# A change to a kernel

A Trainium2 kernel in raw Bass. Each change is traced through the code before it is run; then its result is given, and at the end why.

## The inputs

The reference program's inputs, by name, type and shape:

~~~text
L0_attn_x: float32 [2, 1024, 512]
L0_attn_Wqkv: float32 [512, 384]
L0_attn_bqkv: float32 [384]
L0_attn_Wo: float32 [128, 512]
L0_attn_bo: float32 [512]
L0_ffn_gate_qweight: int32 [64, 1376]
L0_ffn_gate_scales: float32 [4, 1376]
L0_ffn_gate_qzeros: int32 [4, 172]
L0_ffn_gate_g_idx: int32 [512]
L0_ffn_up_qweight: int32 [64, 1376]
L0_ffn_up_scales: float32 [4, 1376]
L0_ffn_up_qzeros: int32 [4, 172]
L0_ffn_up_g_idx: int32 [512]
L0_ffn_down_qweight: int32 [172, 512]
L0_ffn_down_scales: float32 [10, 512]
L0_ffn_down_qzeros: int32 [10, 64]
L0_ffn_down_g_idx: int32 [1376]
~~~

## The kernel

This version passes the check below. Parts that the changes do not touch are left out, as marked.

~~~python
from contextlib import ExitStack
import numpy as np
import concourse.bass as bass
from concourse import mybir
F32 = mybir.dt.float32
F32R = mybir.dt.float32r
BF16 = mybir.dt.bfloat16
I32 = mybir.dt.int32
ALU = mybir.AluOpType
ACT = mybir.ActivationFunctionType
AX_X = mybir.AxisListType.X
P = 128
TOKENS, HID, INTER = 2048, 512, 1376
PACK, BITS, GROUP = 8, 4, 128
ROWS = 512
RT = ROWS // P
KT = HID // P
NT = -(-INTER // P)
GK, GD = HID // GROUP, INTER // GROUP
HEAD = HID // 4
SEQ = 1024
QT = SEQ // P
# ... lines 23 to 25 left out
A11, A12, S1, S2, S3, A22, S4 = range(7)
A21 = 7
# ... lines 28 to 35 left out
D_COLS = D_TILES * P
D_FROM = INTER - D_COLS
TURN_HALVES = tuple((what, kt) for what in (A11, A12, A21, A22) for kt in range(2))
# ... lines 39 to 45 stand in the diff
def width(i):
    return min(P, INTER - i * P)
def macaron(nc, x, w_qkv, b_qkv, w_o, b_o, packed, scales, zeros, g_idx, ident, shifts, groups, out):
    ctx = ExitStack()
    with ctx:
# ... lines 51 to 68 left out
        blk = place("blk", [P, 7, 2, 2, ROWS], F32R)
# ... lines 70 to 106 left out
        blk_f = place("blk_f", [P, 7, 2, 2, ROWS], F32, blk_at)
# ... lines 108 to 148 left out
        bo = place("bo", [P, HID], F32, blk_at + (S4 * 4 + 1) * ROWS * 4)
        over_ring = placer(ring_at, h2_at)
        qT = over_ring("qT", [P, 2, SEQ], F32R)
# ... lines 152 to 170 left out
        def down_bank(q, half, r):
            if q == 0 and half:
                return (3, 2, 0, 1)[r]
# ... lines 174 to 180 stand in the diff
        Q_BANK, K_BANK, V_BANK, VT_BANK = (5, 1), (6, 4), (4, 0), (7, 0)
        QKV_ORDER = ((2, 0, 1), (1, 2, 0))
        wsaved = nc.dram_tensor("wsaved", [NT, P, 7, 4 * P], F32, kind="Internal").ap()
# ... lines 184 to 200 left out
        s_silu, s_rhi, s_whi, s_th13, s_th24, s_p1, s_g1, s_g2, s_hhi, s_x21, s_xhi, s_shi = (
            sem(n) for n in ("s_silu", "s_rhi", "s_whi", "s_th13", "s_th24", "s_p1", "s_g1", "s_g2", "s_hhi", "s_x21", "s_xhi", "s_shi"))
        s_ahi, s_qhi, s_qkvhi, s_exp, s_phi, s_ohi, s_out = (
            sem(n) for n in ("s_ahi", "s_qhi", "s_qkvhi", "s_exp", "s_phi", "s_ohi", "s_out"))
        s_unp, s_int, s_wf, s_tab, s_oh, s_h, s_rlo, s_t13, s_tlo13 = (
            sem(n) for n in ("s_unp", "s_int", "s_wf", "s_tab", "s_oh", "s_h", "s_rlo", "s_t13", "s_tlo13"))
        s_u2, s_u3, s_c22, s_c21, s_u1, s_h1, s_hlo, s_sum, s_bn, s_var, s_nmr, s_half, s_xsum, s_xlo, s_slo34 = (
            sem(n) for n in ("s_u2", "s_u3", "s_c22", "s_c21", "s_u1", "s_h1", "s_hlo", "s_sum", "s_bn", "s_var", "s_nmr", "s_half",
                             "s_xsum", "s_xlo", "s_slo34"))
        s_alo, s_qkvlo, s_max, s_nmx, s_plo, s_olo, s_rinv, s_last = (
            sem(n) for n in ("s_alo", "s_qkvlo", "s_max", "s_nmx", "s_plo", "s_olo", "s_rinv", "s_last"))
        s_cst, s_cut, s_ohd, s_rstd, s_wlo, s_t24, s_tlo24, s_h2, s_slo12, s_qlo, s_xb, s_att = (
            sem(n) for n in ("s_cst", "s_cut", "s_ohd", "s_rstd", "s_wlo", "s_t24", "s_tlo24", "s_h2", "s_slo12", "s_qlo", "s_xb", "s_att"))
        s_ln = [sem(f"s_ln{t}") for t in range(12)]
        def f32(ap):
            return ap.bitcast(F32)
# ... lines 217 to 222 left out
        def turned(q, what, kt):
            return (0, 8, 32, 40)[q] + (TURN_TILES if q % 2 else TURN_HALVES).index((what, kt)) + 1
        def split(q, what, kt):
            return 6 * (q - 1) + (SPLIT_TILES if q % 2 else SPLIT_HALVES).index((what, kt)) + 1
        def copied(q, kt):
            return 2 * (q - 1) + kt + 1
        def summed(q, what, kt):
            return 8 * (q - 1) + (SUM_TILES if q % 2 else SUM_HALVES).index((what, kt)) + 1
        def summed_lo(q, what, kt):
            mine = [s for s in (LOW_TILES if q % 2 else LOW_HALVES) if (s[0] in (S1, S2)) == (what in (S1, S2))]
            return 4 * (q - 1) + mine.index((what, kt)) + 1
        PLAIN_USES = tuple((half, i) for half in range(2) for i in range(NT))
        USES = tuple((0, i) for i in range(NT - 1)) + ((1, 0), (1, 1), (0, NT - 1)) + tuple((1, i) for i in range(2, NT))
        def use(q, half, i):
            return len(USES) * q + (USES if q else PLAIN_USES).index((half, i))
# ... lines 238 to 254 left out
        T_ORDER = (NT - 1,) + tuple(range(NT - 1))
        def t_blocks(i):
            return t_last[:, :, :, :, :] if i == NT - 1 else plain(i)
        def fp32_t(t, i):
# ... lines 259 to 264 stand in the diff
        def row_tiles(dram, first):
            return dram[first:first + ROWS, :].rearrange("(r p) c -> p r c", p=P)
        def flat(ap, n_cols):
# ... lines 268 to 314 left out
        def _(sp):
# ... lines 316 to 422 left out
            for n in range(NT - 2):
                if n == 0:
                    sp.wait_ge(s_turn, turned(1, A12, 1))
# ... lines 426 to 475 left out
            for q in (2, 3):
                src = stream[TOKENS:2 * TOKENS, :]
                load_residual(2 * q + 4, src, (q % 2) * SEQ)
                for n in range(ordinal(q, 0), ordinal(q, NT)):
                    if n == NT:
                        sp.wait_ge(s_turn, turned(2, A22, 1))
# ... lines 482 to 491 left out
        def _(pe):
# ... lines 493 to 510 left out
            def turn_block(q, what, kt):
                t = {1: 2, 2: 8, 3: 10}[q] + (what in (A21, A22))
                turn_tile(turn_at(q, what, kt), t, kt + (2 if what in (A12, A22) else 0))
            def turn(t, kts):
                for k in kts:
                    turn_tile(TURN_BANK[k], t, k)
# ... lines 517 to 568 left out
            def plain_top():
# ... lines 570 to 597 left out
                pe.wait_ge(s_ln[1], RT)
# ... lines 599 to 616 left out
            def product_1(q, i):
                n = ordinal(q, i)
                pe.wait_ge(d_ring[slot_of(n)][0], 16 * (n // 2 + 1))
                if i == 0:
                    pe.wait_ge(s_xlo, split(q, A11, 1))
                    if q == 2:
                        pe.wait_ge(s_exp, 2 * QT)
                else:
                    pe.wait_ge(s_g1, n)
                product(q, P1, product_bank(q, 0), slot_of(n), i).then_inc(s_P1, 1)
            def product_6(q, i):
                n = ordinal(q, i)
                if i == 0:
                    pe.wait_ge(s_slo12, summed_lo(q, S2, 1))
                    if q == 2:
                        pe.wait_ge(s_xlo, split(q, A22, 1))
# ... lines 633 to 635 left out
            def product_5(q, i):
                n = ordinal(q, i)
                if i == 0:
                    pe.wait_ge(s_slo12, summed_lo(q, S1, 1))
                    pe.wait_ge(s_xlo, split(q, A22, 1))
# ... lines 641 to 643 left out
            def product_2(q, i):
                n = ordinal(q, i)
                if i == 0:
                    pe.wait_ge(s_xlo, split(q, A12, 1))
                pe.wait_ge(s_p1, n + 1)
                product(q, P2, product_bank(q, 0), slot_of(n), i, True).then_inc(s_P2, 1)
            def product_7(q, i):
                n = ordinal(q, i)
                pe.wait_ge(d_ring[slot_of(n)][1], 16 * (n // 2 + 1))
                if i == 0:
                    pe.wait_ge(s_slo34, summed_lo(q, S3, 1))
                pe.wait_ge(s_u2, n + 1)
                product(q, P7, product_bank(q, 1), slot_of(n), i, True).then_inc(s_P7, 1)
            def product_4(q, i):
                n = ordinal(q, i)
                if i == 0:
                    pe.wait_ge(s_xlo, split(q, A22, 1))
                pe.wait_ge(s_u3, n + 1)
                product(q, P4, product_bank(q, 1), slot_of(n), i, True).then_inc(s_P4, 1)
            def product_3(q, i):
                n = ordinal(q, i)
                if i == 0:
                    pe.wait_ge(s_slo34, summed_lo(q, S4, 1))
# ... lines 667 to 687 left out
            def bottom(q):
# ... lines 689 to 693 left out
                for i in range(2, NT):
                    down(q, 1, i)
                    if i == first:
                        pe.wait_ge(s_sum, 2 * RT * q + RT)
                        if q == 1:
                            pe.wait_ge(s_ln[4], RT)
# ... lines 700 to 702 left out
                    if i == second:
                        if q == 1:
                            pe.wait_ge(s_ln[5], RT)
                            pe.wait_ge(s_alo, KT)
# ... lines 707 to 709 left out
            def turn_pair(q, kt):
                t = {1: 2, 3: 10}[q]
                pe.wait_ge(s_ln[t], RT)
                pe.wait_ge(s_ln[t + 1], RT)
                if kt:
                    pe.wait_ge(s_x21, copied(q, 0))
                turn_block(q, A21, kt)
                if kt:
                    pe.wait_ge(s_xlo, split(q, A11, 0))
                turn_block(q, A11, kt)
                if kt:
                    pe.wait_ge(s_xlo, split(q, A22, 0))
                turn_block(q, A22, kt)
                if kt:
                    pe.wait_ge(s_xlo, split(q, A12, 0))
                turn_block(q, A12, kt)
            pe.wait_ge(d_small, 32)
            keep_warm(10)
            for r in range(RT):
                pe.wait_ge(s_ln[0], r + 1)
# ... lines 730 to 745 left out
            def qkv_product(a, j):
                half = a % 2
                src = x_turned(a)
                for k in range(KT):
                    if j == QKV_ORDER[half][0]:
                        pe.wait_ge(s_alo, KT * a + k + 1)
                    mm = passes(ps[:, (Q_BANK, K_BANK, V_BANK)[j][half], :], lambda h: wq[:, h, k, j * HEAD:(j + 1) * HEAD],
                                lambda h: src[:, h, k, :], k == 0, k == KT - 1)
                mm.then_inc(s_qkv, 1)
            def turn_v(a):
                pe.wait_ge(s_qkvhi, 4 * a + (2 if a % 2 else 1))
                for r in range(RT):
                    mm = pe.transpose(ps[:, VT_BANK[a % 2], r * P:(r + 1) * P], vt[:, r * P:(r + 1) * P], idt[:, :])
                mm.then_inc(s_vturn, 1)
            def qkv_first(a):
                if a == 0:
                    pe.wait_ge(s_sum, 4 * RT - 2)
                    pe.wait_ge(s_qlo, KT)
                    qkv_product(a, 2)
                    pe.wait_ge(s_sum, 4 * RT)
                    qkv_product(a, 0)
                qkv_product(a, 1)
                if a:
                    pe.wait_ge(s_out, QT)
                    turn(4 + a + 1, (2, 3))
                turn_v(a)
            def qkv_second(a):
# ... lines 773 to 798 stand in the diff
            def score(b, j):
                m = QT * b + j
                if j >= 2:
                    pe.wait_ge(s_exp, m - 1)
                for half in range(2):
                    mm = passes(ps[:, 4 + 2 * (j % 2) + half, :], lambda h: qT[:, h, j * P:(j + 1) * P],
                                lambda h: kT[:, h, half * 512:(half + 1) * 512], True, True)
                mm.then_inc(s_score, 1)
            def turn_p(b, j):
                m = QT * b + j
                pe.wait_ge(s_exp, m + 1)
                for half in range(2):
                    if j:
                        pe.wait_ge(s_plo, 2 * m + half - 1)
                    for k in range(4):
                        c = half * 4 + k
                        mm = pe.transpose(ps[:, PT_BANK + half, k * P:(k + 1) * P], pr[:, j % 2, c * P:(c + 1) * P], idt[:, :])
                    mm.then_inc(s_pturn, 1)
            def pv(b, g):
                pe.wait_ge(s_plo, 2 * QT * b + 4 * g + 4)
                if g:
                    pe.wait_ge(s_olo, 4 * b + g)
                for c in range(QT):
                    mm = passes(ps[:, PV_BANK, 0:2 * P], lambda h: v[:, h, c, :], lambda h: pT[:, g % 2, h, c, :],
                                c == 0, c == QT - 1)
                mm.then_inc(s_pv, 1)
            def project(b, j):
                g = j // 2
                pe.wait_ge(s_olo, 4 * b + g + 1)
                if j and not by_dve(b, j):
# ... lines 829 to 837 stand in the diff
                            turn_p(b, j)
                            if j == 2:
                                pe.wait_ge(s_qlo, KT + 1)
                            project(b, j - 2)
                        if g < 3:
                            score(b, j + 2)
# ... lines 844 to 867 stand in the diff
            product_5(2, 0)
            product_7(2, 0)
            product_4(2, 0)
# ... lines 871 to 876 left out
        def _(act):
            def copy(dst, src):
                return act.activation(dst, src, ACT.Copy)
            def ln_apply(t, tiles=range(RT)):
                act.wait_ge(s_nmr, {0: 1, 2: 2, 3: 3}[t])
                for r in tiles:
                    act.activation(x_rows(t)[:, r, :], x_rows(t)[:, r, :], ACT.Identity, bias=nmr[:, t % 2, r:r + 1],
                                   scale=rstd[:, t % 2, r:r + 1]).then_inc(s_ln[t], 1)
            def rows_hi(t):
                for k in range(KT):
                    act.wait_ge(s_turn, KT * t + k + 1)
                    bank = TURN_BANK[k] if t else 4 + k
                    copy((xT0, xT1)[t][:, 0, k, :], ps[:, bank, :]).then_inc(s_rhi, 1)
            def w_hi(u):
# ... lines 891 to 893 left out
                copy(unit_weights(u, 0), unit_view(u, wf[:, u % 2, :])).then_inc(s_whi, 1)
            def t_blocks_hi(j):
# ... lines 896 to 900 left out
                copy(t_blocks(i)[:, 0:4:2, 0, :, :], fp32_t(t13, i)).then_inc(s_th13, 1)
                act.wait_ge(s_t24, 4 * j + 4)
                copy(t_blocks(i)[:, 1:4:2, 0, :, :], fp32_t(t24, i)).then_inc(s_th24, 1)
            def plain_hi(half, i):
# ... lines 905 to 908 left out
                copy(hT[0:w, e % 3, 0, :], hidden(i)[0:w, :] if half else hs[0:w, i % 2, :]).then_inc(s_hhi, 1)
# ... lines 910 to 922 left out
            def plain_bottom():
                for i in range(NT):
# ... lines 925 to 933 left out
                    if i in (5, 6, 8, 9):
                        ln_apply(2 if i < 7 else 3, (0, 1) if i in (5, 8) else (2, 3))
# ... lines 936 to 938 left out
            def x21(q, kt):
                act.wait_ge(s_turn, turned(q, A21, kt))
                copy(blk_f[:, S3, 1, kt, :], ps[:, turn_at(q, A21, kt), :]).then_inc(s_x21, 1)
            def x_hi(q, what, kt):
                act.wait_ge(s_turn, turned(q, what, kt))
                copy(blk[:, what, 0, kt, :], ps[:, turn_at(q, what, kt), :]).then_inc(s_xhi, 1)
            def sum_hi(q, what, kt):
# ... lines 946 to 952 stand in the diff
                    act.wait_ge(s_c21, n - 1)
                w = width(n % NT)
                copy(p1s[0:w, n % 2, :], ps[0:w, product_bank(n // NT + 1, 0), :]).then_inc(s_p1, 1)
# ... lines 956 to 967 left out
            def top_hi(q, i):
# ... lines 969 to 972 left out
                copy(hT[0:w, e % 3, 0, :], u2[0:w, n % 2, :]).then_inc(s_hhi, 1)
            def bottom_hi(q, i):
# ... lines 975 to 980 left out
                copy(hT[0:w, e % 3, 0, :], hidden(i)[0:w, :]).then_inc(s_hhi, 1)
            def pair(q, first=0):
                for i in range(first, NT):
                    n = ordinal(q, i)
                    first_out(n)
# ... lines 986 to 991 left out
            def tiles_hi(q, kt):
                x21(q, kt)
                x_hi(q, A11, kt)
                x_hi(q, A22, kt)
                x_hi(q, A12, kt)
            def bottom(q):
                first, second = {0: (4, 7), 1: (2, 4), 2: (2, 5), 3: (NT, NT)}[q]
                for i in range(2, NT):
                    bottom_hi(q, i)
                    if q == 1:
                        if i == 2:
                            act.wait_ge(s_P3, NT)
                            act.wait_ge(d_wq, 16)
                            for k in range(KT):
                                copy(wq[:, 0, k, :], wq_raw[:, k, :]).then_inc(s_qhi, 1)
                            act.wait_ge(d_wo, 16)
                            copy(wo[:, 0, :], wo_raw[:, :]).then_inc(s_qhi, 1)
# ... lines 1009 to 1022 left out
            def t_hi(a, kts):
                for k in kts:
                    act.wait_ge(s_turn, 16 + KT * a + k + 1)
                    copy(x_turned(a)[:, 0, k, :], ps[:, TURN_BANK[k], :]).then_inc(s_ahi, 1)
# ... lines 1027 to 1033 left out
            ln_apply(0)
# ... lines 1035 to 1043 left out
            def p_hi(b, j):
                m, g = QT * b + j, j // 2
                for half in range(2):
                    act.wait_ge(s_pturn, 2 * m + half + 1)
                    if g >= 2 and j % 2 == 0 and half == 0:
                        act.wait_ge(s_pv, 4 * b + g - 1)
                    copy(pT[:, g % 2, 0, 4 * half:4 * half + 4, (j % 2) * P:(j % 2 + 1) * P],
                         ps[:, PT_BANK + half, :].rearrange("p (k c) -> p k c", k=4)).then_inc(s_phi, 1)
            def exp(b, j):
# ... lines 1053 to 1056 left out
                act.activation(pr[:, j % 2, :], ps[:, 4 + 2 * (j % 2):6 + 2 * (j % 2), :].rearrange("p a c -> p (a c)"), ACT.Exp,
                               bias=nmx[:, j:j + 1], scale=SCALE, accum_out=sums[:, j:j + 1]).then_inc(s_exp, 1)
# ... lines 1059 to 1065 left out
            def v_bias(a):
                act.wait_ge(s_qkv, 3 * a + (2 if a % 2 else 1))
                act.activation(vt[:, :], ps[:, V_BANK[a % 2], :], ACT.Identity, bias=bqkv[:, 2:3]).then_inc(s_qkvhi, 1)
            def qk_hi(a, j, dst):
                half = a % 2
                act.wait_ge(s_qkv, 3 * a + QKV_ORDER[half].index(j) + 1)
                act.activation(dst[:, 0, half * ROWS:(half + 1) * ROWS], ps[:, (Q_BANK, K_BANK)[j][half], :], ACT.Identity,
                               bias=bqkv[:, j:j + 1]).then_inc(s_qkvhi, 1)
            def v_hi(a):
                half = a % 2
                act.wait_ge(s_vturn, a + 1)
                copy(v[:, 0, 4 * half:4 * half + 4, :].rearrange("p c d -> p (c d)"), ps[:, VT_BANK[half], :]).then_inc(s_qkvhi, 1)
            for b in range(2):
                a = 2 * b
                if b == 0:
                    v_bias(0)
                qk_hi(a, 0, qT)
# ... lines 1083 to 1085 left out
                v_hi(a)
                a = 2 * b + 1
                qk_hi(a, 1, kT)
# ... lines 1089 to 1106 stand in the diff
                    if g < 3:
                        exp(b, 2 * g + 2)
                    if g in (1, 2):
                        exp(b, 2 * g + 3)
# ... lines 1111 to 1119 stand in the diff
                    copy(oT[:, g % 2, 0, :], ps[:, PV_BANK, 0:2 * P]).then_inc(s_ohi, 1)
                    if g == 0:
                        exp(b, 3)
                if b == 0:
# ... lines 1124 to 1138 stand in the diff
            bottom(2)
            pair(3)
            bottom(3)
        @block.vector
        def _(dve):
            def minus(dst, a, b):
                return dve.tensor_tensor(out=dst, in0=a, in1=b, op=ALU.subtract)
# ... lines 1146 to 1154 left out
            def ln_var(t):
                dve.wait_ge(s_bn, RT * (t + 1))
                dve.memset(spare[:, :], 0.0)
                for r in range(RT):
                    aggr = dve.bn_aggr(mv[:, t % 2, r, :], stats[:, t % 2, r, :])
                aggr.then_inc(s_var, 1)
                dve.wait_ge(s_var, 2 * t + 1)
                dve.tensor_scalar(rstd[:, t % 2, :], mv[:, t % 2, :, 1], EPS, None, ALU.add).then_inc(s_var, 1)
# ... lines 1163 to 1166 left out
            def ln_apply(t):
                dve.wait_ge(s_rstd, t + 1)
                for r in range(RT):
                    dve.tensor_scalar(x_rows(t)[:, r, :], x_rows(t)[:, r, :], mv[:, t % 2, r, 0:1], rstd[:, t % 2, r:r + 1],
                                      ALU.subtract, ALU.mult).then_inc(s_ln[t], 1)
            def x_sum(q, what, kt):
                def turned_tile(which):
                    dve.wait_ge(s_xhi, split(q, which, kt))
                    return ps[:, turn_at(q, which, kt), :]
                dst = blk_f[:, what, 1, kt, :]
                a21 = blk_f[:, S3, 1, kt, :]
                if what == S1:
                    dve.wait_ge(s_x21, copied(q, kt))
                    plus(dst, turned_tile(A22), a21).then_inc(s_xsum, 1)
                elif what == S3:
                    dve.wait_ge(s_xsum, summed(q, S1, kt))
                    minus(dst, turned_tile(A11), a21).then_inc(s_xsum, 1)
                elif what == S2:
                    dve.wait_ge(s_xsum, summed(q, S1, kt))
                    minus(dst, blk_f[:, S1, 1, kt, :], turned_tile(A11)).then_inc(s_xsum, 1)
                else:
# ... lines 1188 to 1195 stand in the diff
                if what == S2:
                    dve.wait_ge(s_xsum, summed(2, S1, kt))
                    minus(dst, blk_f[:, S1, 1, kt, :], high).then_inc(s_half, 1)
# ... lines 1199 to 1206 stand in the diff
                    dve.wait_ge(s_xsum, summed(2, S1, kt))
                    minus(dst, high, dst).then_inc(s_half, 1)
                    dve.wait_ge(s_half, half)
                    plus(dst, dst, low).then_inc(s_xsum, 1)
            def x_lo(q, what, kt):
                dve.wait_ge(s_xhi, split(q, what, kt))
                minus(blk[:, what, 1, kt, :], ps[:, turn_at(q, what, kt), :], f32(blk[:, what, 0, kt, :])).then_inc(s_xlo, 1)
            def sum_lo(q, what, kt):
                dve.wait_ge(s_shi, summed(q, what, kt))
                minus(blk[:, what, 1, kt, :], blk_f[:, what, 1, kt, :], f32(blk[:, what, 0, kt, :])).then_inc(s_slo34, 1)
            def rows_lo(t):
                dst = (xT0, xT1)[t]
                for k in range(KT):
                    bank = TURN_BANK[k] if t else 4 + k
                    dve.wait_ge(s_rhi, KT * t + k + 1)
                    minus(dst[:, 1, k, :], ps[:, bank, :], f32(dst[:, 0, k, :])).then_inc(s_rlo, 1)
# ... lines 1223 to 1230 left out
            def dequantise(u, unpack_next=True):
# ... lines 1232 to 1236 left out
                minus(unit_view(u, wi[:, :]), flat, unit_view(u, ps[:, Z_BANK, :])).then_inc(s_int, 1)
# ... lines 1238 to 1244 left out
            def plain_lo(half, i):
                e, w = use(0, half, i), width(i)
                dve.wait_ge(s_hhi, e + 1)
                minus(hT[0:w, e % 3, 1, :], hidden(i)[0:w, :] if half else hs[0:w, i % 2, :], f32(hT[0:w, e % 3, 0, :]))\
                    .then_inc(s_hlo, 1)
            def plain_top():
# ... lines 1251 to 1253 left out
                for i in range(NT):
# ... lines 1255 to 1265 left out
                    if i == 4:
                        ln_var(1)
# ... lines 1268 to 1271 left out
            def first_blocks(j):
# ... lines 1273 to 1277 left out
                minus(t, b[:, 2:4, 0, :, :], b[:, 0:4:2, 0, :, :]).then_inc(s_t13, 1)
# ... lines 1279 to 1281 left out
                minus(t, t, b[:, 0:4:2, 1, :, :]).then_inc(s_t13, 1)
            def first_blocks_lo(j):
# ... lines 1284 to 1286 left out
                minus(t_blocks(i)[:, 0:4:2, 1, :, :], t, f32(t_blocks(i))[:, 0:4:2, 0, :, :]).then_inc(s_tlo13, 1)
# ... lines 1288 to 1332 left out
            def top_lo(q, i):
                e, n, w = use(q, 0, i), ordinal(q, i), width(i)
                dve.wait_ge(s_hhi, e + 1)
                minus(hT[0:w, e % 3, 1, :], u2[0:w, n % 2, :], f32(hT[0:w, e % 3, 0, :])).then_inc(s_hlo, 1)
            def bottom_lo(q, i):
# ... lines 1338 to 1342 left out
                minus(hT[0:w, e % 3, 1, :], hidden(i)[0:w, :], f32(hT[0:w, e % 3, 0, :])).then_inc(s_hlo, 1)
# ... lines 1344 to 1395 left out
            def t_lo(a, kts):
                dst = x_turned(a)
                for k in kts:
                    dve.wait_ge(s_ahi, KT * a + k + 1)
                    minus(dst[:, 1, k, :], ps[:, TURN_BANK[k], :], f32(dst[:, 0, k, :])).then_inc(s_alo, 1)
# ... lines 1401 to 1404 left out
            ln_var(0)
# ... lines 1406 to 1426 left out
            def maximum(b, j):
                m = QT * b + j
                dve.wait_ge(s_score, m + 1)
                dve.reduce_max(mx[:, j:j + 1], ps[:, 4 + 2 * (j % 2):6 + 2 * (j % 2), :].rearrange("p a c -> p (a c)"), AX_X)\
                    .then_inc(s_max, 1)
                dve.wait_ge(s_max, m + 1)
                dve.tensor_scalar(nmx[:, j:j + 1], mx[:, j:j + 1], -SCALE, None, ALU.mult).then_inc(s_nmx, 1)
            def p_lo(b, j):
                m, g = QT * b + j, j // 2
                for half in range(2):
                    dve.wait_ge(s_phi, 2 * m + half + 1)
                    at_ = (slice(4 * half, 4 * half + 4), slice((j % 2) * P, (j % 2 + 1) * P))
                    minus(pT[:, g % 2, 1, at_[0], at_[1]], ps[:, PT_BANK + half, :].rearrange("p (k c) -> p k c", k=4),
                          f32(pT[:, g % 2, 0, at_[0], at_[1]])).then_inc(s_plo, 1)
            def inverse(b, j):
                dve.wait_ge(s_exp, QT * b + j + 1)
                dve.reciprocal(rinv[:, j:j + 1], sums[:, j:j + 1]).then_inc(s_rinv, 1)
# ... lines 1444 to 1450 left out
            def qk_lo(a, j, dst):
                half = a % 2
                dve.wait_ge(s_qkvhi, 4 * a + QKV_ORDER[half].index(j) + 1)
                cols = slice(half * ROWS, (half + 1) * ROWS)
                dve.scalar_tensor_tensor(out=dst[:, 1, cols], in0=ps[:, (Q_BANK, K_BANK)[j][half], :], scalar=bqkv[:, j:j + 1],
                                         in1=f32(dst[:, 0, cols]), op0=ALU.add, op1=ALU.subtract).then_inc(s_qkvlo, 1)
            def v_lo(a):
                half = a % 2
                dve.wait_ge(s_qkvhi, 4 * a + 4)
                rows_ = slice(4 * half, 4 * half + 4)
                minus(v[:, 1, rows_, :].rearrange("p c d -> p (c d)"), ps[:, VT_BANK[half], :],
                      f32(v[:, 0, rows_, :]).rearrange("p c d -> p (c d)")).then_inc(s_qkvlo, 1)
# ... lines 1463 to 1468 stand in the diff
                ln_var(t)
                qk_lo(a, 0, qT)
                if b == 0:
                    ln_apply(t)
                qk_lo(a, 1, kT)
                if b:
                    t_lo(3, (2, 3))
                    ln_apply(t)
                v_lo(a)
                a, t = 2 * b + 1, 7 + 2 * b
# ... lines 1479 to 1491 stand in the diff
                v_lo(a)
                for g in range(QT // 2):
                    if g:
                        p_lo(b, 2 * g)
                    if g < 3:
                        maximum(b, 2 * g + 2)
                    if g:
                        p_lo(b, 2 * g + 1)
                    inverse(b, 2 * g)
                    inverse(b, 2 * g + 1)
                    if g < 3:
# ... lines 1503 to 1529 stand in the diff
            top_lo(2, 0)
            pair(2, 1)
# ... lines 1532 to 1535 left out
        def _(pool):
            def minus(dst, a, b):
                return pool.tensor_tensor(out=dst, in0=a, in1=b, op=ALU.subtract)
            def deviation(t):
                pool.wait_ge(s_var, 2 * (t + 1))
                pool.tensor_tensor(out=rstd[:, t % 2, :], in0=rstd[:, t % 2, :], in1=mhalf[:, :], op=ALU.pow).then_inc(s_rstd, 1)
            def ln_apply(t, tiles=range(RT)):
                pool.wait_ge(s_rstd, t + 1)
                for r in tiles:
                    pool.tensor_scalar(x_rows(t)[:, r, :], x_rows(t)[:, r, :], mv[:, t % 2, r, 0:1], rstd[:, t % 2, r:r + 1],
                                       ALU.subtract, ALU.mult).then_inc(s_ln[t], 1)
            def w_lo(u):
                pool.wait_ge(s_whi, u + 1)
                minus(unit_weights(u, 1), unit_view(u, wf[:, u % 2, :]), f32(unit_weights(u, 0))).then_inc(s_wlo, 1)
            def second_blocks(j):
# ... lines 1551 to 1555 left out
                minus(t[:, 0, :, :], b[:, 3, 0, :, :], t1[:, 0, :, :]).then_inc(s_t24, 1)
# ... lines 1557 to 1559 left out
                minus(t[:, 1, :, :], b[:, 1, 0, :, :], t[:, 0, :, :]).then_inc(s_t24, 1)
                pool.wait_ge(s_t24, 4 * j + 3)
                pool.tensor_tensor(out=t[:, 1, :, :], in0=t[:, 1, :, :], in1=b[:, 1, 1, :, :], op=ALU.add).then_inc(s_t24, 1)
                pool.wait_ge(s_th24, j + 1)
# ... lines 1564 to 1571 stand in the diff
                pool.wait_ge(s_g2, n + 1)
                pool.wait_ge(s_c22, n + 1)
                pool.tensor_tensor(out=hidden(i)[0:w, :], in0=hidden(i)[0:w, :], in1=u3[0:w, n % 2, :], op=ALU.mult).then_inc(s_h2, 1)
            def pair(q):
                t = {1: 4, 2: 10}.get(q)
                for i in range(NT):
                    if t and i in (4, 7):
                        deviation(t + (i == 7))
                        ln_apply(t + (i == 7))
                    hidden_bottom(ordinal(q, i))
            def bottom(q):
                for kt in range(2):
                    for what in (S1, S2):
                        sum_lo(q + 1, what, kt)
# ... lines 1586 to 1597 left out
            deviation(0)
# ... lines 1599 to 1603 left out
            for u in range(UNITS):
                if u == 16:
                    deviation(1)
                w_lo(u)
            for j in range(NT):
                if j in (3, 6):
                    deviation(j // 3 + 1)
# ... lines 1611 to 1613 left out
            for k in range(KT):
                pool.wait_ge(s_qhi, k + 1)
                minus(wq[:, 1, k, :], wq_raw[:, k, :], f32(wq[:, 0, k, :])).then_inc(s_qlo, 1)
            pool.wait_ge(s_qhi, KT + 1)
            minus(wo[:, 1, :], wo_raw[:, :], f32(wo[:, 0, :])).then_inc(s_qlo, 1)
# ... lines 1619 to 1625 left out
                pool.wait_ge(s_out, QT * b + j + 1)
                pool.tensor_tensor(out=xres[:, j % RT, :], in0=xres[:, j % RT, :], in1=osb[:, j % 2, :], op=ALU.add)\
                    .then_inc(s_att, 1)
# ... lines 1629 to 1646 stand in the diff
            pair(2)
            bottom(2)
            pair(3)
# ... lines 1650 to 1672 left out
~~~

## The check

Each version is built for the chip and then run in the instruction-level simulator with its race detector on. The run must end, and the outputs must be finite and agree with the reference within bounds. A version can fail by a data race, a semaphore race, a deadlock, NaN or inf, wrong values, a read of memory that it has not written, or a refusal by the build. The simulator fills memory that was never written with NaN and refuses most reads of bytes that still belong to an earlier tile.

## Change 1, to the kernel above

~~~diff
--- before.py
+++ after.py
@@ -39,7 +39,7 @@
 TURN_TILES = tuple((what, kt) for kt in range(2) for what in (A21, A11, A22, A12))
 SPLIT_HALVES = tuple((what, kt) for what in (A11, A12, A22) for kt in range(2))
 SPLIT_TILES = tuple((what, kt) for kt in range(2) for what in (A11, A22, A12))
-SUM_HALVES = tuple((what, kt) for what in (S1, S2, S4, S3) for kt in range(2))
+SUM_HALVES = tuple((what, kt) for what in (S1, S2, S3, S4) for kt in range(2))
 SUM_TILES = tuple((what, kt) for kt in range(2) for what in (S1, S3, S2, S4))
 LOW_HALVES = tuple((what, kt) for what in (S2, S1, S3, S4) for kt in range(2))
 LOW_TILES = tuple((what, kt) for kt in range(2) for what in (S1, S2, S3, S4))
@@ -174,7 +174,7 @@
             return 4 - LOW[q] + r if half == 0 else LOW[q] + (r - 1) % 4
         def turn_at(q, what, kt):
             if q == 2:
-                return {A11: (2, 3), A12: (0, 1), A21: (5, 6), A22: (7, 5)}[what][kt]
+                return {A11: 4, A12: 6, A21: 4, A22: 6}[what] + kt
             return LOW[q] + (A11, A21, A22, A12).index(what)
         TURN_BANK = (2, 3, 0, 1)
         PT_BANK, PV_BANK, OUT_BANK = 2, 0, 1
@@ -259,6 +259,8 @@
             return t[:, :, :, 0:width(i)]
         def ordinal(q, i):
             return NT * (q - 1) + i
+        def sum_place(q, what):
+            return S4 if q == 2 and what == S2 else what
         def slot_of(n):
             return (n + 1) % 2
         B_KEPT, ALL_KEPT = 32, 48
@@ -773,26 +775,25 @@
                 t, b = 4 + a, a // 2
                 pe.wait_ge(s_qkvhi, 4 * (a - 1) + 1)
                 qkv_product(a, 1)
+                if b:
+                    qkv_product(a, 2)
+                    pe.wait_ge(s_qkvlo, 3 * a + 1)
+                    score(b, 0)
+                    score(b, 1)
+                    qkv_product(a, 0)
+                    turn_p(b, 0)
+                    turn_p(b, 1)
+                    turn_v(a)
+                    return
                 pe.wait_ge(s_ln[t + 1], RT)
-                if a == 1:
-                    turn(t + 1, range(KT))
-                else:
-                    for what in (A11, A12):
-                        for kt in range(2):
-                            turn_block(2, what, kt)
+                turn(t + 1, range(KT))
                 pe.wait_ge(s_qkvlo, 3 * a + 1)
                 score(b, 0)
                 score(b, 1)
-                if a == 1:
-                    pe.wait_ge(s_alo, KT * (a + 1) + 3)
-                else:
-                    pe.wait_ge(s_xlo, split(2, A12, 0))
+                pe.wait_ge(s_alo, KT * (a + 1) + 3)
                 qkv_product(a, 2)
                 turn_p(b, 0)
-                if a == 1:
-                    pe.wait_ge(s_alo, KT * (a + 1) + 4)
-                else:
-                    pe.wait_ge(s_xlo, split(2, A12, 1))
+                pe.wait_ge(s_alo, KT * (a + 1) + 4)
                 qkv_product(a, 0)
                 turn_p(b, 1)
                 turn_v(a)
@@ -829,9 +830,43 @@
                     pe.wait_ge(s_out, QT * b + j)
                 passes(ps[:, out_bank(b, j), :], lambda h: oT[:, g % 2, h, (j % 2) * P:(j % 2 + 1) * P],
                        lambda h: wo[:, h, :], True, True).then_inc(s_proj, 1)
+            def turn_ahead(j):
+                what = {2: A11, 3: A12, 4: A21, 5: A22}[j]
+                pe.wait_ge(s_ln[8 + (j >= 4)], RT)
+                pe.wait_ge(s_exp, QT + j + 1)
+                for kt in range(2):
+                    turn_block(2, what, kt)
+            def turned_out(j):
+                if j == 4:
+                    pe.wait_ge(s_x21, copied(2, 1))
+                else:
+                    pe.wait_ge(s_xlo, split(2, {2: A11, 3: A12, 5: A22}[j], 1))
+            def later_heads():
+                for g in range(QT // 2):
+                    for j in (2 * g, 2 * g + 1):
+                        if g in (1, 2):
+                            turn_ahead(j)
+                        if g:
+                            turn_p(1, j)
+                            project(1, j - 2)
+                    if g < 3:
+                        for j in (2 * g, 2 * g + 1):
+                            if g:
+                                turned_out(j)
+                            score(1, j + 2)
+                    if g == 0:
+                        pe.wait_ge(s_qkvlo, 12)
+                    if g == 3:
+                        product_1(2, 0)
+                    pv(1, g)
+                project(1, QT - 2)
+                project(1, QT - 1)
             for b in range(2):
                 qkv_first(2 * b)
                 qkv_second(2 * b + 1)
+                if b:
+                    later_heads()
+                    break
                 for g in range(QT // 2):
                     for j in (2 * g, 2 * g + 1):
                         if g:
@@ -844,24 +879,12 @@
                     if g == 0:
                         pe.wait_ge(s_qkvlo, 3 * (2 * b + 2))
                     if g == 3:
-                        if b == 0:
-                            qkv_product(2, 2)
-                        else:
-                            pe.wait_ge(s_ln[9], RT)
-                            turn_block(2, A21, 0)
-                            turn_block(2, A21, 1)
-                            turn_block(2, A22, 0)
+                        qkv_product(2, 2)
                     pv(b, g)
-                if b:
-                    pe.wait_ge(s_x21, copied(2, 0))
-                    turn_block(2, A22, 1)
-                    product_1(2, 0)
-                else:
-                    pe.wait_ge(s_ln[7], RT)
-                    turn(7, (0, 1))
+                pe.wait_ge(s_ln[7], RT)
+                turn(7, (0, 1))
                 project(b, QT - 2)
-                if b == 0:
-                    qkv_product(2, 0)
+                qkv_product(2, 0)
                 project(b, QT - 1)
             product_2(2, 0)
             product_6(2, 0)
@@ -946,7 +969,7 @@
                 act.wait_ge(s_xsum, summed(q, what, kt))
                 if q == 2 and what == S4 and kt == 1:
                     act.wait_ge(s_xb, 2 * QT)
-                copy(blk[:, what, 0, kt, :], blk_f[:, what, 1, kt, :]).then_inc(s_shi, 1)
+                copy(blk[:, what, 0, kt, :], blk_f[:, sum_place(q, what), 1, kt, :]).then_inc(s_shi, 1)
             def first_out(n):
                 act.wait_ge(s_P1, n + 1)
                 if n >= 2:
@@ -1089,18 +1112,25 @@
                 if b == 0:
                     t_hi(2, range(KT))
                 else:
-                    for what in (A11, A12):
-                        for kt in range(2):
-                            x_hi(2, what, kt)
+                    v_bias(a)
                 exp(b, 0)
                 exp(b, 1)
-                v_bias(a)
-                p_hi(b, 0)
+                if b == 0:
+                    v_bias(a)
+                    p_hi(b, 0)
                 qk_hi(a, 0, qT)
+                if b:
+                    p_hi(b, 0)
                 p_hi(b, 1)
                 v_hi(a)
                 for g in range(QT // 2):
                     for j in (2 * g, 2 * g + 1):
+                        if b and g in (1, 2):
+                            for kt in range(2):
+                                if j == 4:
+                                    x21(2, kt)
+                                else:
+                                    x_hi(2, {2: A11, 3: A12, 5: A22}[j], kt)
                         if g:
                             p_hi(b, j)
                             scaled(b, j - 2)
@@ -1111,9 +1141,9 @@
                     if b == 0 and g == 3:
                         v_bias(2)
                     if b == 1 and g == 3:
-                        x21(2, 0)
-                        x21(2, 1)
-                        x_hi(2, A22, 0)
+                        sum_hi(2, S1, 0)
+                        sum_hi(2, S1, 1)
+                        first_out(NT)
                     act.wait_ge(s_pv, 4 * b + g + 1)
                     if g >= 2:
                         act.wait_ge(s_proj, QT * b + 2 * g - 2)
@@ -1124,15 +1154,13 @@
                     t_hi(3, (0, 1))
                     scaled(b, QT - 2)
                     scaled(b, QT - 1)
-            x_hi(2, A22, 1)
-            first_out(NT)
-            for what in (S1, S2):
-                for kt in range(2):
-                    sum_hi(2, what, kt)
+            for kt in range(2):
+                sum_hi(2, S2, kt)
+            for kt in range(2):
+                sum_hi(2, S3, kt)
             silu_top(NT)
-            for what in (S4, S3):
-                for kt in range(2):
-                    sum_hi(2, what, kt)
+            for kt in range(2):
+                sum_hi(2, S4, kt)
             silu_bottom(NT)
             top_hi(2, 0)
             pair(2, 1)
@@ -1188,8 +1216,8 @@
                     dve.wait_ge(s_xsum, summed(q, S2, kt))
                     minus(dst, turned_tile(A12), blk_f[:, S2, 1, kt, :]).then_inc(s_xsum, 1)
             def x_sum_split(what, kt):
-                dst = blk_f[:, what, 1, kt, :]
-                half = 2 * (S2, S4, S3).index(what) + kt + 1
+                dst = blk_f[:, sum_place(2, what), 1, kt, :]
+                half = 2 * (S2, S3, S4).index(what) + kt + 1
                 top = A12 if what == S4 else A11
                 high, low = f32(blk[:, top, 0, kt, :]), f32(blk[:, top, 1, kt, :])
                 dve.wait_ge(s_xlo, split(2, top, kt))
@@ -1199,8 +1227,9 @@
                     dve.wait_ge(s_half, half)
                     minus(dst, dst, low).then_inc(s_xsum, 1)
                 elif what == S4:
-                    dve.wait_ge(s_xsum, summed(2, S2, kt))
-                    minus(dst, high, blk_f[:, S2, 1, kt, :]).then_inc(s_half, 1)
+                    dve.wait_ge(s_shi, summed(2, S2, kt))
+                    dve.wait_ge(s_slo12, summed_lo(2, S2, kt))
+                    minus(dst, high, dst).then_inc(s_half, 1)
                     dve.wait_ge(s_half, half)
                     plus(dst, dst, low).then_inc(s_xsum, 1)
                 else:
@@ -1463,6 +1492,28 @@
             def heads_out(b, g):
                 dve.wait_ge(s_ohi, 4 * b + g + 1)
                 minus(oT[:, g % 2, 1, :], ps[:, PV_BANK, 0:2 * P], f32(oT[:, g % 2, 0, :])).then_inc(s_olo, 1)
+            def later_heads():
+                for g in range(QT // 2):
+                    for j in (2 * g, 2 * g + 1):
+                        if j in (2, 3):
+                            for kt in range(2):
+                                x_lo(2, A11 if j == 2 else A12, kt)
+                        if j == 5:
+                            for kt in range(2):
+                                x_sum(2, S1, kt)
+                            for kt in range(2):
+                                x_lo(2, A22, kt)
+                        if g:
+                            p_lo(1, j)
+                    inverse(1, 2 * g)
+                    inverse(1, 2 * g + 1)
+                    if g < 3:
+                        maximum(1, 2 * g + 2)
+                        maximum(1, 2 * g + 3)
+                    else:
+                        for kt in range(2):
+                            x_sum_split(S2, kt)
+                    heads_out(1, g)
             for b in range(2):
                 a, t = 2 * b, 6 + 2 * b
                 ln_stats(t)
@@ -1479,13 +1530,17 @@
                 qk_lo(a, 1, kT)
                 if b == 0:
                     t_lo(2, range(KT))
-                else:
-                    for what in (A11, A12):
-                        for kt in range(2):
-                            x_lo(2, what, kt)
                 maximum(b, 0)
                 maximum(b, 1)
                 ln_stats(t)
+                if b:
+                    qk_lo(a, 0, qT)
+                    p_lo(b, 0)
+                    p_lo(b, 1)
+                    v_lo(a)
+                    ln_var(t)
+                    later_heads()
+                    break
                 p_lo(b, 0)
                 qk_lo(a, 0, qT)
                 p_lo(b, 1)
@@ -1503,27 +1558,22 @@
                         maximum(b, 2 * g + 3)
                     if g == 1:
                         ln_var(t)
-                    if b == 0 and g == 3:
+                    if g == 3:
                         ln_apply(t)
-                    if b == 1 and g == 3:
-                        x_sum(2, S1, 0)
-                        x_lo(2, A22, 0)
                     heads_out(b, g)
                 if b == 0:
                     t_lo(3, (0, 1))
-            x_sum(2, S1, 1)
-            x_lo(2, A22, 1)
-            x_sum_split(S2, 0)
-            x_sum_split(S2, 1)
+            for kt in range(2):
+                x_sum_split(S3, kt)
             total(1, QT - 2)
             total(1, QT - 1)
-            for what in (S4, S3):
-                for kt in range(2):
-                    x_sum_split(what, kt)
+            for kt in range(2):
+                sum_lo(2, S3, kt)
             middle(NT)
-            for what in (S3, S4):
-                for kt in range(2):
-                    sum_lo(2, what, kt)
+            for kt in range(2):
+                x_sum_split(S4, kt)
+            for kt in range(2):
+                sum_lo(2, S4, kt)
             up_bottom(NT)
             gate_bottom(NT)
             up_top(NT)
@@ -1564,8 +1614,9 @@
                 minus(t_blocks(i)[:, 1:4:2, 1, :, :], t, f32(t_blocks(i))[:, 1:4:2, 0, :, :]).then_inc(s_tlo24, 1)
             def sum_lo(q, what, kt):
                 pool.wait_ge(s_shi, summed(q, what, kt))
-                pool.wait_ge(s_xsum, summed(q, S2 if what == S1 else S4, kt))
-                minus(blk[:, what, 1, kt, :], blk_f[:, what, 1, kt, :], f32(blk[:, what, 0, kt, :])).then_inc(s_slo12, 1)
+                if what == S1 or q != 2:
+                    pool.wait_ge(s_xsum, summed(q, S2 if what == S1 else S4, kt))
+                minus(blk[:, what, 1, kt, :], blk_f[:, sum_place(q, what), 1, kt, :], f32(blk[:, what, 0, kt, :])).then_inc(s_slo12, 1)
             def hidden_bottom(n):
                 i = n % NT
                 w = width(i)
@@ -1629,18 +1680,15 @@
             for b in range(2):
                 deviation(6 + 2 * b)
                 add_bias(b, range(RT))
-                if b == 0:
-                    deviation(7)
+                deviation(7 + 2 * b)
+                if b:
+                    ln_apply(9)
                 for j in range(QT):
                     if not by_dve(b, j):
                         pool.wait_ge(s_xb, QT * b + j + 1)
                         total(b, j)
                     if 2 <= j <= RT + 1:
                         add_bias(b, [j - 2 + RT])
-                    if b == 1 and j == 1:
-                        deviation(9)
-                    if b == 1 and 1 <= j <= RT:
-                        ln_apply(9, [j - 1])
             for what in (S2, S1):
                 for kt in range(2):
                     sum_lo(2, what, kt)
~~~

### Trace

1. Hunks, in order.
 - `SUM_HALVES`: S3 before S4, which renumbers `s_xsum`/`s_shi`.
 - `turn_at` for q=2: A11 and A21 in banks 4,5; A12 and A22 in 6,7.
 - `sum_place`: the fp32 sum S2 sits in S4's low half of `blk_f`.
 - PE `qkv_second(3)`: V product before the scores; the A11/A12 turns leave.
 - PE `turn_ahead`, `turned_out`, `later_heads`: turns at j=2..5; `product_1(2, 0)` before `pv(1, 3)`.
 - PE tail of b=1 removed; b=0 is kept.
 - ACT: `sum_hi` source, `v_bias(3)` earlier, `x_hi`/`x21` at g=1,2, S1 and `first_out` at g=3, tail reordered.
 - DVE: `x_sum_split`, `later_heads`, b=1 body, tail.
 - Pool: `sum_lo` source and waits; `deviation(9)`, `ln_apply(9)` before the totals.
 - SP is untouched.

2. New order for a=3. PE runs K (bank 4, `s_qkv` 10), V (bank 0, 11), scores 0 and 1 (banks 4,5 and 6,7), Q (bank 1, 12). Is bank 0 free for V? It held the turned k=2 of t=7, and the K product waits `s_alo` up to 4*3+3+1=16, after those reads. Bank 4 held V(2): `s_qkvhi` 9 covers its read. Scores wait `s_qkvlo` 10; DVE's ninth increment is `v_lo(2)`, so banks 5, 6 and 7 are released too. Closed.

3. ACT increments `s_qkvhi`: K 13, `v_bias` 14, Q 15, `v_hi` 16. `turn_v(3)` waits 14, `qk_lo(3,0)` waits 15, `v_lo` waits 16. `vt` is rewritten after `s_qkv` 11, which PE issues after `turn_v(2)`; the Trainium skill's TensorE page says matmuls complete in program order. Closed. `turn_p(1,1)` waits `s_plo` 17 and 18, and DVE's `p_lo(1,0)` supplies both without needing a later PE step.

4. Bank sharing of turns and scores. j=2: `pe.wait_ge(s_exp, QT + j + 1)` is 11, so exp(1,2) has read banks 4,5. `maximum(1,2)` read them before, since exp takes `nmx`. A11 then goes to 4,5; `turned_out(2)` waits `split(2,A11,1)` = 6+1+1 = 8 before score 4. j=3: exp count 12, A12 in 6,7, `s_xlo` 10, score 5. j=4: A21 in 4,5, `s_x21` for kt=1, score 6. j=5: A22 in 6,7; DVE does `x_sum(2,S1)` on both, then `x_lo` (12), score 7. Could `x_sum` still be reading when score 7 starts? Its reads precede the `x_lo` instructions on the strict FIFO VectorE, which holds back the next operation until its pipe drains. Closed.

5. Progress, g=1. PE: turn A11, `turn_p` 2, project 0, turn A12, `turn_p` 3, project 1, scores 4,5, pv. ACT: `x_hi` A11, `p_hi` 2, `scaled` 0, `x_hi` A12, `p_hi` 3, `scaled` 1, exps 4,5. DVE: `x_lo` A11, `p_lo` 2, `x_lo` A12, `p_lo` 3, maxima 4,5. Among these three, each waits only on something earlier in the other lists. At g=3 ACT's two `sum_hi(2,S1)` have `s_xsum` 9 and 10 from g=2. No cycle among these three.

6. Pool's `deviation(9)` waits `s_var` 20. DVE gives it at `ln_var(9)`, after `v_lo(3)`, which needs no total of b=1. Then `ln_apply(9)` feeds `s_ln[9]` for j=4. Closed.

7. Sums. `s_xsum` at q=2: S1 9,10; S2 11,12; S3 13,14; S4 15,16, the order DVE issues. `s_half` likewise is S2 1,2; S3 3,4; S4 5,6. S2 sits in S4's low half: ACT copies it, Pool subtracts from it, then S4 waits `s_shi` and `s_slo12` before `minus(dst, high, dst)`, giving A12-S2. `summed_lo` gives S2 5,6 and S1 7,8, as Pool issues them. Pool overwrites S1's sum only after `s_xsum` of S2; S3 uses a21, not S1. `bo` is at block S4*4+1, the high half's kt=1, disjoint from S4's low half and still guarded by `s_xb` 16. Closed.

8. `product_1(2, 0)` now stands before `pv(1, 3)`. Its waits: n=11, slot (11+1)%2=0, `d_ring[0][0]` >= 96, `s_xlo` 8, `s_exp` 16. Who loads n=11, and when? The load itself is left out; SP has `if n == NT: sp.wait_ge(s_turn, turned(2, A22, 1))`, with NT=11 and value 32+7+1=40. In the earlier code that 40th turn was `turn_block(2, A22, 1)`, issued after `pv(1, 3)`. In-order completion on PE therefore made 40 mean "every score and every pv of b=1 is finished".

9. Where is the 40th turn now? In `turn_ahead(5)`, at g=2. After it PE still issues `turn_p(1,5)`, score(1,6), score(1,7), pv(1,2), `turn_p` 6 and 7, and pv(1,3). Does the ring share bytes with what they read? `over_ring = placer(ring_at, h2_at)` and `qT = over_ring("qT", [P, 2, SEQ], F32R)`: qT is placed over the ring, 2*1024*4 = 8192 bytes per partition, as the first buffer of the region at `ring_at`. One streamed block is a `wsaved` row of 7*512*4 = 14336 bytes. If slot 0 is at `ring_at`, it covers all of qT. If slot 1 is, n=12 goes there next, and slot 0 covers whatever follows qT in the region. The ring declaration and lines 152 to 170 are left out.

10. Does another wait hold the load back? Lines 482 to 491 are left out. A wait for `s_pv` 8 ahead of the load would leave `product_1` waiting on a load that waits on `pv(1, 3)` behind it, a hang. A wait on older ring products (n=9) is satisfied long before attention. Nothing printed orders the n=11 DMA with score(1,6) or score(1,7), which read `qT[:, h, j * P:...]` at columns 768 to 1023. Score 6 waits for `s_x21` and score 7 for `s_xlo` 12, neither tied to the DMA. The write is thus unordered with reads of qT, and probably with neighbouring attention buffers. A race detector sees this whatever the timing; data landing early would also corrupt scores.

11. Remaining places. `first_out(11)` needs `s_P1` 12 and `s_c21` 10, both available. In the tail ACT does `sum_hi` S3 before `silu_top` and DVE `sum_lo` S3 before `middle`; product_7 then has `s_slo34` for S3, and S4 comes before product_3. No second fault is visible.

12. Ranking: the bank reuse, counters and in-place sums close. The unchanged SP gate is the fault: its semaphore value 40 moved from after the last pv to the middle of the heads, freeing the ring while qT still lives over it. The forecast is a data race between the ring's weight DMA and PE reads of the attention buffers. The reservation is the unseen placement and SP lines.

Verdict before the run: it fails with a data race (chance of passing: 17 in 100).

### Result

The version passed the check. It also gave the right result on a Trainium2 chip.

## Why change 1 passed

A near version deadlocked:

~~~text
DeadlockException: Deadlock detected!
simulate(): machine quiescent with 8 timeline(s) still parked — deadlock:
  Core 0: PL waits for DVE, DVE waits for PE, PE waits for PL.
  Core 0: PL is stuck at I-8746 (TensorTensor, kernel.py:1585): s_xsum (Sem216) is 14 and must be >= 15. DVE I-7814 (TensorTensor, kernel.py:1173) would add 1, but comes 3 instructions after I-7809, where DVE is stuck; 9 more instructions would add to it.
  Core 0: DVE is stuck at I-7809 (TensorTensor, kernel.py:1173): s_P6 (Sem163) is 11 and must be >= 12. PE I-3693 (Matmult, kernel.py:497) would add 1, but comes 6 instructions after I-3687, where PE is stuck; 21 more instructions would add to it.
[cut]
~~~

From that version to this one:

~~~diff
--- before.py
+++ after.py
@@ -260,4 +260,6 @@
         def ordinal(q, i):
             return NT * (q - 1) + i
+        def sum_place(q, what):
+            return S4 if q == 2 and what == S2 else what
         def slot_of(n):
             return (n + 1) % 2
@@ -968,5 +970,5 @@
                 if q == 2 and what == S4 and kt == 1:
                     act.wait_ge(s_xb, 2 * QT)
-                copy(blk[:, what, 0, kt, :], blk_f[:, what, 1, kt, :]).then_inc(s_shi, 1)
+                copy(blk[:, what, 0, kt, :], blk_f[:, sum_place(q, what), 1, kt, :]).then_inc(s_shi, 1)
             def first_out(n):
                 act.wait_ge(s_P1, n + 1)
@@ -1215,5 +1217,5 @@
                     minus(dst, turned_tile(A12), blk_f[:, S2, 1, kt, :]).then_inc(s_xsum, 1)
             def x_sum_split(what, kt):
-                dst = blk_f[:, what, 1, kt, :]
+                dst = blk_f[:, sum_place(2, what), 1, kt, :]
                 half = 2 * (S2, S3, S4).index(what) + kt + 1
                 top = A12 if what == S4 else A11
@@ -1226,6 +1228,7 @@
                     minus(dst, dst, low).then_inc(s_xsum, 1)
                 elif what == S4:
-                    dve.wait_ge(s_xsum, summed(2, S2, kt))
-                    minus(dst, high, blk_f[:, S2, 1, kt, :]).then_inc(s_half, 1)
+                    dve.wait_ge(s_shi, summed(2, S2, kt))
+                    dve.wait_ge(s_slo12, summed_lo(2, S2, kt))
+                    minus(dst, high, dst).then_inc(s_half, 1)
                     dve.wait_ge(s_half, half)
                     plus(dst, dst, low).then_inc(s_xsum, 1)
@@ -1612,6 +1615,7 @@
             def sum_lo(q, what, kt):
                 pool.wait_ge(s_shi, summed(q, what, kt))
-                pool.wait_ge(s_xsum, summed(q, S2 if what == S1 else S4, kt))
-                minus(blk[:, what, 1, kt, :], blk_f[:, what, 1, kt, :], f32(blk[:, what, 0, kt, :])).then_inc(s_slo12, 1)
+                if what == S1 or q != 2:
+                    pool.wait_ge(s_xsum, summed(q, S2 if what == S1 else S4, kt))
+                minus(blk[:, what, 1, kt, :], blk_f[:, sum_place(q, what), 1, kt, :], f32(blk[:, what, 0, kt, :])).then_inc(s_slo12, 1)
             def hidden_bottom(n):
                 i = n % NT
~~~

The tightest place is the low half of S2, which holds its fp32 sum until the low part is written over it. S4 needs that sum, so the older `sum_lo` made Pool wait for S4 before overwriting S2.

In the near version that wait was `s_xsum` >= 15, which is `summed(2, S4, 0)`, while the count stood at 14 after S3. DVE was stuck on `s_P6` >= 12, likely in `middle(NT)`, which stands before the S4 sums. The twelfth `s_P6` increment is `product_6(2, 0)`, which waits `s_slo12` for S2 from Pool. PE's own stuck line is likely that wait. This closes the printed circle of PL, DVE and PE.

`return S4 if q == 2 and what == S2 else what` keeps S2's fp32 sum in S4's low half. Pool then writes S2's low half without destroying it, so `if what == S1 or q != 2:` can drop the wait on S4. S4 is formed in place by `minus(dst, high, dst)`, after `s_shi` 12 and `s_slo12` 6 for kt=1 show that ACT and Pool have read the sum. For kt=0 the values are 11 and 5. The rule comes from the code and the message: a wait may be dropped once the overwrite it guarded is gone.

The trace in hindsight. Steps 10 and 12 went wrong. Step 9 wrote "If slot 0 is at `ring_at`, it covers all of qT" and treated a block as one transfer of 14336 bytes. Step 10 turned "Nothing printed orders" into a race. The overlap and the missing order were both assumed. Step 12 then called the unchanged SP gate "the fault" and forecast a data race on that ground alone. The race detector reported none.

The printed waits show that a block arrives in parts: `product_1` waits only `d_ring[slot_of(n)][0]`, and `product_7` waits `[1]`. Step 8's observation about value 40 was correct but only raised a question, as the load of n=11 and its gate are left out, and `ring_at` alone gives neither slot's address. The printed code supported no finding there.

Step 7 had the right buffers and counts. It did not say why S2 was moved, nor test the removed Pool wait against `middle(NT)`, which is the circle the near version met. Step 4 leaned on the VectorE drain; the firmer ground is that `s_xlo` 12 is posted by the last of the in-order reads.

To carry over. When a sum is computed later than a wait that protected its in-place source, check that the source has been moved or that the wait cannot close a circle. An overlap whose addresses and gates are not established is an open question, not a race.
